# A change to a kernel

A Trainium2 kernel in raw Bass. Each change is traced through the code before it is run; then its result is given, and at the end why.

## The kernel

This version passes the check below. Parts that the changes do not touch are left out, as marked.

~~~python
import concourse.bass as bass
from concourse import mybir
from concourse.alu_op_type import AluOpType as ALU
from contextlib import ExitStack
N, D, E = 3125, 128, 50000
P = 125
T = N // P
CH = 500
NQ = CH // P
NC = N // CH
SC = NC + 1
LANE = 128
ROWS = (4, 4, 4, 4, 3, 3, 3)
FIRST = (0, 4, 8, 12, 16, 19, 22)
CHUNK = [c for c in range(SC) for _ in range(ROWS[c])]
ET = -(-E // LANE)
EG = 4
WIN = 512 // T
NW = -(-N // WIN)
WC = WIN * T
WH = -(-NW // LANE)
ROUND = 1.5 * 2.0 ** 23
S2 = 256
GL, CL = 5, 3
GATES = 3 * S2
# ... lines 26 to 29 left out
SPAN = 3
SB = SPAN * WH
PAD_SRC, PAD_DST = N + 1, -2
BATCH, RD, LEAD = 4, 3, 8
NBATCH = -(-ET // BATCH)
TILES = NBATCH * BATCH
# ... lines 36 to 39 left out
TABLE = ZF * LANE * ZW
# ... lines 41 to 44 left out
RP, RX = 3, 3
assert TABLE >= DUMP + LANE and TABLE >= (N + 3) * N and PAD_SRC * N < DUMP
f32, f16, bf16, i32 = mybir.dt.float32, mybir.dt.float16, mybir.dt.bfloat16, mybir.dt.int32
ACT = mybir.ActivationFunctionType
X = mybir.AxisListType.X
def gnn_kernel(nc, x, src, dst, ew, aW, aA, cW, cB, gW, wih, whh, bih, bhh, l0w, l0b, l1w, l1b,
               w1, b1, w2, b2, out):
    ctx = ExitStack()
    def dram(name, shape, dt=f32):
        return nc.dram_tensor(name, shape, dt).ap()
    WT = dram("WT", (TABLE, 1))
    sD = dram("sD", (1, N))
    digD = dram("digD", (EG * LANE, 8, LANE), f16)
    nearD = dram("nearD", (EG * LANE * LANE, 1))
    scatD = dram("scatD", (LANE, 2, TILES), i32)
    VD = dram("VD", (GL, LANE, 2 * GATES))
    whhD = dram("whhD", (LANE, 2 * GATES))
    l0D = dram("l0D", (LANE, 3 * 256))
    l1D = dram("l1D", (LANE, 2 * LANE))
    w12D = dram("w12D", (LANE, 2 * LANE))
    xhD = dram("xhD", (P, T, D))
    hnD = dram("hnD", (P, T, 2, S2), f16)
    hTD = dram("hTD", (128, 2, N))
    xhTD = dram("xhTD", (128, N))
    x1D = dram("x1D", (P, T, D))
    xh1D = dram("xh1D", (P, T, D))
    x2D = dram("x2D", (P, T, D))
    with ctx:
        def sem(name):
            return ctx.enter_context(nc.semaphore(name))
        banks = ctx.enter_context(nc.psum_tensor("banks", [128, 8, 512], f32))
        PS = [banks[:, i, :] for i in range(8)]
        big = ctx.enter_context(nc.sbuf_tensor("big", [128, T * N // 2 + 1], f32))
        A = big[:].bitcast(f16)[0:P, 0:T * N].rearrange("p (t n) -> p t n", n=N)
        def kept(name, shape, dt=f32):
            return ctx.enter_context(nc.sbuf_tensor(name, shape, dt))
        col = kept("cols", [P, 4, T])
# ... lines 82 to 123 stand in the diff
        size, at = 1, used[0]
        for n in shape[1:]:
            size *= n
        used[0] += -(-size // (2 if dt == f16 else 1))
        assert used[0] <= T * N // 2, name
        v = big[0:shape[0], at:used[0]]
        if dt != f32:
            v = v.bitcast(dt)
        dims = " ".join(f"d{i}" for i in range(1, len(shape)))
        kw = {f"d{i}": shape[i] for i in range(2, len(shape))}
        return v[:, 0:size].rearrange(f"p ({dims}) -> p {dims}", **kw) if len(shape) > 2 else v[:, 0:size]
    return sb
def root(V_, done, y, v, tmp):
    done(V_.tensor_scalar(y.bitcast(i32), v.bitcast(i32), -0.5, float(0x5F3759DF), ALU.mult, ALU.add))
# ... lines 138 to 141 left out
def prepare(nc, sem, PS, big, edges, x, src, dst, ew, aW, aA, gW, wih, whh, l0w, l1w, w1, w2,
            digD, nearD, VD, whhD, l0D, l1D, w12D, xhD):
    with ExitStack() as c:
        sb = pieces(big)
        (ecol, wcol, wp, rank, visits, scol, trow, ident, identh, pairs, nodes, first, place, past, dump) = (edges[n] for n in (
            "ecol", "wcol", "wp", "rank", "visits", "scol", "trow", "ident", "identh", "pairs", "nodes", "first", "place", "past", "dump"))
# ... lines 148 to 182 left out
        xn = sb("xn", [P, T, D])
        h = sb("h", [P, T, D])
        hT = sb("hT", [128, N])
        stats = sb("stats", [P, T, 6])
# ... lines 187 to 205 left out
        loaded, a_in, w_in, g_in, rest_in, eloaded, ew_in, padded, made, chain = (
            sem(s) for s in ("loaded", "a_in", "w_in", "g_in", "rest_in", "eloaded", "ew_in", "padded", "made", "chain"))
        edge_t, edge_c, w_t, w_c, v_t, v_c, v_st = (
            sem(s) for s in ("edge_t", "edge_c", "w_t", "w_c", "v_t", "v_c", "v_st"))
        x_in, u_t, u_c, red_r, outs, cs_out, gathered, found, row_t, row_c, gath_t, gath_c, h_r, ht_t, ht_c, tr_t, tr_c = (
            sem(s) for s in ("x_in", "u_t", "u_c", "red_r", "outs", "cs_out", "gathered", "found", "row_t", "row_c", "gath_t", "gath_c",
                             "h_r", "ht_t", "ht_c", "tr_t", "tr_c"))
        dve_did = sem("dve_did")
        EDGES, CS, ABC, CAND, UPPER, TILES_, ROWS, REP, SCALED, DIGITS, LESS = range(1, 12)
        MADE, ALL = 7, 17
        def runs(nat, rows, cols, tr, per=4):
# ... lines 217 to 240 left out
        XA, xt = 13, x.rearrange("(k p) d -> p k d", p=P)
        assert VSTEPS <= LATE + SC - 1
        with nc.Block() as block:
# ... lines 244 to 313 left out
            def _(pe):
# ... lines 315 to 329 left out
                def feature_row(ch):
# ... lines 331 to 336 left out
                    nc.tensor.matmul(PS[(0, 5)[ch % 2]][0:P + 1, 0:w], ub[:], hT[:, ch * CH:ch * CH + w], start=True, stop=True).then_inc(tr_t, 1)
                pe.wait_ge(made, MADE)
                pe.wait_ge(loaded, 16)
# ... lines 340 to 356 left out
                pe.wait_ge(edge_c, EG)
# ... lines 358 to 376 left out
                for b in range(SPAN):
                    if b >= 2:
                        pe.wait_ge(gath_c, b - 1)
                    for q in range(2):
                        for hf in range(WH):
                            a = (q * WH + hf) * LANE
                            last = nc.tensor.transpose(PS[6 + b % 2][:, a:a + LANE], gath[:, q, b, hf, :], ident[:])
                    last.then_inc(gath_t, 1)
                pe.wait_ge(gath_c, SPAN)
                for ch in range(SC):
# ... lines 387 to 389 left out
                    for q in range(wid(ch) // P):
                        last = nc.tensor.transpose(PS[6 + ch % 2][:, q * P:(q + 1) * P], h[:, ch * NQ + q, :], ident[0:P, 0:P])
# ... lines 392 to 395 left out
                        feature_row(ch - 1)
                feature_row(SC - 1)
            @block.scalar
            def _(act):
# ... lines 400 to 408 stand in the diff
                    nc.scalar.copy(tr[:, b, a * 128:(a + m) * 128], PS[i % 6][:, 0:m * 128]).then_inc(w_c, 1)
                def folded(i):
                    l, j = i // 4, i % 4
                    act.wait_ge(v_t, i + 1)
# ... lines 413 to 416 left out
                    if j == 3:
# ... lines 418 to 420 left out
                        act.dma_start(VD[l], V[:, l % 2, :]).then_inc(v_st, 16)
                def affine(ch):
                    for q in range(wid(ch) // P):
                        j = ch * NQ + q
                        last = nc.scalar.activation(h[:, j, :], xn[:, j, :], ACT.Relu, bias=st[:, 3, j:j + 1], scale=st[:, 2, j:j + 1])
                    last.then_inc(h_r, 1)
                def turned(ch):
                    act.wait_ge(ht_t, ch + 1)
                    nc.scalar.copy(hT[:, ch * CH:ch * CH + wid(ch)], PS[6 + ch % 2][:, 0:wid(ch)]).then_inc(ht_c, 1)
                weights(0)
                for g in range(EG):
                    act.wait_ge(edge_t, g + 1)
                    nc.scalar.copy(ecol[:, :, g * LANE:(g + 1) * LANE], PS[6 + g % 2][:].rearrange("p (a t) -> p a t", a=4)).then_inc(edge_c, 1)
# ... lines 434 to 459 left out
            def _(dve):
                n = [0]
                def done(ins):
                    n[0] += 1
                    ins.then_inc(chain, 1)
                    dve.wait_ge(chain, n[0])
# ... lines 466 to 468 left out
                V_.scalar_tensor_tensor(near1[:], ef[:, 1], float(N), ef[:, 0], ALU.mult, ALU.add).then_inc(dve_did, 1)
# ... lines 470 to 485 left out
                each = lambda a: a[:, :, None].to_broadcast([128, EG, NW])
                bases = base[:, None, :].to_broadcast([128, EG, NW])
# ... lines 488 to 493 left out
                for g in range(1, EG):
# ... lines 495 to 502 left out
                done(V_.tensor_scalar(tmp[:], tmp[:], -ROUND, None, ALU.add))
                V_.tensor_scalar(digit(2), cs[:, :, 1, :], -float(P // 2 + 1), None, ALU.add)
                V_.tensor_scalar(digit(4), tmp[:], -float(DIGIT // 2), None, ALU.add)
                done(V_.scalar_tensor_tensor(tmp[:], tmp[:], -float(DIGIT), ef[:, 1], ALU.mult, ALU.add))
# ... lines 507 to 517 stand in the diff
                done(V_.memset(rows4[:], 0.0))
                done(V_.tensor_scalar(flat[:, 0:NW], red[:, 0, :], -1.0, FAR, ALU.mult, ALU.add))
                done(V_.tensor_scalar(flat[:, 0:NW], flat[:, 0:NW], float(ET - 1), None, ALU.min))
                done(V_.tensor_scalar(flat[:, 2 * LANE:2 * LANE + NW], red[:, 1, :], -1.0, 0.0, ALU.add, ALU.max))
                done(V_.tensor_tensor(rows4[:], rows4[:], ident[:, None, :].to_broadcast([128, 4, LANE]), ALU.mult))
# ... lines 523 to 530 stand in the diff
                left = [a[:].rearrange("p g e -> p (g e)") for a in (near, part)]
                done(V_.tensor_copy(wp[:, :, 0], w))
                for q in range(2):
# ... lines 534 to 539 stand in the diff
                done(V_.tensor_tensor(edge4[:].rearrange("p (a h) e -> p a h e", a=2), edge4[:].rearrange("p (a h) e -> p a h e", a=2),
                                      low[:, None, :, None].to_broadcast([128, 2, WH, LANE]), ALU.subtract))
                done(V_.tensor_scalar(inside[:], edge4[:], 1.0, None, ALU.is_ge))
                done(V_.scalar_tensor_tensor(inside[:], edge4[:], float(WIN * N), inside[:], ALU.is_le, ALU.mult))
                done(V_.tensor_tensor(inside[:], inside[:], lanes[:], ALU.mult))
# ... lines 545 to 574 left out
                dve.wait_ge(gathered, 16 * SB)
# ... lines 576 to 585 left out
                V_.tensor_copy(vis[:, 1, :], PS[0][0:1, WH * LANE:WH * LANE + NW]).then_inc(row_c, 1)
# ... lines 587 to 600 left out
                def rows_of(lo, hi):
                    for ch in range(lo, hi):
                        dve.wait_ge(tr_t, ch + 1)
                        V_.tensor_copy(trow[:, ch * CH:ch * CH + wid(ch)], PS[(0, 5)[ch % 2]][0:P + 1, 0:wid(ch)]).then_inc(tr_c, 1)
                rows_of(0, SC)
def counts(nc, sem, PS, banks, A, edges, sD, digD, scatD, WT):
    with ExitStack() as c:
        def sb(name, shape, dt=f32):
            return c.enter_context(nc.sbuf_tensor(name, shape, dt))
        scol, trow, comb, sib, keyc, wc, wp, rank, wcol, visits, pairs, nodes, first, place, past, dump = (edges[n] for n in (
# ... lines 611 to 619 left out
        (oh_made, win_r, win_out, late_r, x_made, x_prod, x_added, gap_r, eq_r, eq_used, outs, chain, dve_did) = (sem("w_" + n) for n in names)
        d_in = [sem(f"w_d{i}") for i in range(RD)]
# ... lines 622 to 627 left out
        assert sum(len(v) for v in due.values()) == NBATCH and NBATCH * BATCH == TILES and TILES <= 512
        def rest(eng, window):
            end = eng.value_load(visits[0:1, 3, 0:1], min_val=1, max_val=NW - 1)
# ... lines 631 to 637 left out
        with nc.Block() as block:
# ... lines 639 to 656 left out
            def _(dve):
# ... lines 658 to 667 left out
                def done(ins):
                    n[0] += 1
                    ins.then_inc(chain, 1)
                    dve.wait_ge(chain, n[0])
# ... lines 672 to 678 left out
                V_.tensor_tensor(scat[:, 0, :], wc[:, 0:nt], keyc[:, 0:nt], ALU.add).then_inc(dve_did, 1)
                dve.wait_ge(win_out, NW)
                dve.wait_ge(win_r, NW)
# ... lines 682 to 699 left out
            def _(act):
                def same(b):
# ... lines 702 to 704 left out
                    nc.scalar.activation(eq[:, b % 2].rearrange("p t e -> p (t e)"), PS[2 + b % 2][:], ACT.Relu, bias=1.0, scale=2.0).then_inc(eq_r, 1)
                for w in range(NW):
                    act.wait_ge(win_r, w + 1)
                    nc.scalar.copy(A[:, :, cols(w)], PS[w % 2][0:P, 0:width(w)].rearrange("p (n a) -> p a n", a=T)).then_inc(win_out, 1)
# ... lines 709 to 711 left out
            def _(pe):
                def gap(b):
                    pe.wait_ge(d_in[b % RD], 32 * (b // RD) + 32)
# ... lines 715 to 741 left out
                def more(w, n):
                    v0, v1 = span(pe, w)
                    with pe.Fori(v0, v1) as v:
                        pe.wait_ge(x_made, v + 1)
                        nc.tensor.matmul(PS[0][0:P, 0:WC], ohs[:, 0, 0], ohp[:, 0, 0], start=True, stop=True).then_inc(x_prod, 1)
                rest(pe, more)
class Done:
    def __init__(self, eng, sem):
        self.eng, self.sem, self.n = eng, sem, 0
    def __call__(self, ins, start=None):
        self.n += 1
        ins.then_inc(self.sem, 1)
        self.eng.wait_ge(self.sem, self.n if start is None else start + self.n)
def scatter(nc, pool, sems, lists, scatD, WT, first, end):
    got, added = sems
    stage = (0, SPLIT).index(first)
    pool.dma_start(lists[:], scatD[:, :, first:end]).then_inc(got, 16)
    pool.wait_ge(got, 16 * stage + 16)
    for t in range(first, end):
        nc.gpsimd.indirect_dma_start(out=WT, out_offset=bass.IndirectOffsetOnAxis(ap=lists[:, 0, t - first:t - first + 1], axis=0),
# ... lines 762 to 782 stand in the diff
        stats = sb("stats", [P, NQ, 6])
        mv = sb("mv", [P, NQ, 2])
        rs = sb("rsa", [P, 4, NQ])
# ... lines 786 to 796 stand in the diff
        segs = [list(range(FIRST[g], FIRST[g] + ROWS[g])) for g in range(SC)]
        steps = [(ch, g) for ch in range(SC) for g in range(SC)]
        units, cells = {}, {}
        for s, (ch, g) in enumerate(steps):
# ... lines 801 to 804 left out
        unit_list, cell_list = list(units), list(cells)
# ... lines 806 to 815 left out
        def cols(g):
            return slice(FIRST[g] * P, (FIRST[g] + ROWS[g]) * P)
        with nc.Block() as block:
            @block.sync
            def _(sp):
                sp.dma_start(W[:], aW).then_inc(loaded, 16)
                def fetch(s):
                    g = steps[s][1]
                    if s >= RX:
                        sp.wait_ge(mm_r, cells_of(s - RX)[-1] + 1)
                    sp.dma_start(xh[:, s % RX, 0:len(segs[g]), :], xhD[:, segs[g][0]:segs[g][-1] + 1, :]).then_inc(xh_in[s % RX], 16)
                def residual(ch):
                    if ch:
                        sp.wait_ge(xh_r, ch)
                        sp.wait_ge(x1_out, 16 * ch)
                    sp.dma_start(t[:, 0:rows[ch], :], xt[:, FIRST[ch]:FIRST[ch] + rows[ch], :]).then_inc(x_in, 16)
                def stores(ch):
                    tiles = slice(FIRST[ch], FIRST[ch] + rows[ch])
                    sp.wait_ge(x1_r, ch + 1)
                    sp.dma_start(x1D[:, tiles, :], t[:, 0:rows[ch], :]).then_inc(x1_out, 16)
                def normed(ch):
                    tiles = slice(FIRST[ch], FIRST[ch] + rows[ch])
                    sp.wait_ge(xh_r, ch + 1)
                    sp.dma_start(xh1D[:, tiles, :], y[:, 0:rows[ch], :]).then_inc(xh_out, 16)
                def clear(i):
                    sp.dma_start(WT[i * (LANE * ZW):(i + 1) * (LANE * ZW), :].rearrange("(p a w) o -> p a (w o)", p=LANE, w=ZN),
                                 zero[:].to_broadcast([128, ZW // ZN, ZN])).then_inc(zeros, 16)
                sp.wait_ge(zero_r, 1)
# ... lines 844 to 846 left out
                for s, (ch, g) in enumerate(steps):
# ... lines 848 to 855 left out
                    if s % 2 and 18 + s // 2 < ZF:
                        clear(18 + s // 2)
                    if ch and g == 5:
                        stores(ch - 1)
# ... lines 860 to 869 stand in the diff
                nc.gpsimd.memset(zero[:], 0.0).then_inc(zero_r, 1)
                nc.gpsimd.memset(far[:], BIG).then_inc(made, 1)
                nc.gpsimd.memset(oneh[:], 1.0).then_inc(made, 1)
                g_ = nc.gpsimd
                dn = Done(pool, pchain)
                dn(g_.memset(nhalf[:], -0.5))
                def inverse_root(y_, v, tmp):
                    dn(g_.tensor_tensor(y_, v, nhalf[:].to_broadcast([P, v.shape[1]]), ALU.pow))
# ... lines 878 to 880 left out
                def factors(ch):
                    k = rows[ch]
                    v, y_, tmp, nb = (rs[:, i, 0:k] for i in range(4))
                    pool.wait_ge(var_r, ch + 1)
                    if ch:
                        pool.wait_ge(xh_r, ch)
# ... lines 887 to 890 left out
                    g_.tensor_tensor(nb, tmp, y_, ALU.mult).then_inc(rs_r, 1)
                for ch in range(SC):
                    if not ch:
                        pool.wait_ge(deg_c, 1)
# ... lines 895 to 899 left out
            def _(act):
                act.wait_ge(made, 2)
                def shrink(s):
                    g = steps[s][1]
                    if s >= 2:
                        act.wait_ge(l_r, units_to(s - 2))
                    nc.scalar.activation(half[:, s % 2, 0:len(segs[g]) * P], trow[:, cols(g)], ACT.Copy, scale=ALPHA).then_inc(al_r, 1)
                shrink(0)
                for a in range(T):
                    if a >= 2:
                        act.wait_ge(mx_r, a - 1)
                    nc.scalar.activation(neg[:, a % 2, :], A[:, a, :], ACT.Relu, scale=-BIG, bias=far[:]).then_inc(neg_r, 1)
                shrink(1)
                act.wait_ge(mx_r, T + 1)
                def expo(s, q):
                    ch, g = steps[s]
                    w = len(segs[g]) * P
                    act.wait_ge(l_r, units[s, q] + 1)
                    nc.scalar.activation(slot(s, q)[:, 0:w], slot(s, q)[:, 0:w], ACT.Exp,
                                         bias=mx[:, 2, FIRST[ch] + q:FIRST[ch] + q + 1]).then_inc(e_r, 1)
                def evac(e):
                    act.wait_ge(tp_r, e + 1)
                    if e >= RP:
                        act.wait_ge(mm_r, e - RP + 1)
                    nc.scalar.copy(PT[:, e % RP, 0:width(e)], bank(e)[0:P, 0:width(e)]).then_inc(ev_r, 1)
                def turned(ch):
                    act.wait_ge(mm_r, cells[ch, T - 1] + 1)
                    if ch:
                        act.wait_ge(x1_r, ch)
                    nc.scalar.copy(hT[:, 0:rows[ch] * P], PS[ch % 2][:, 0:rows[ch] * P]).then_inc(hT_r, 1)
                def smooth(ch):
                    act.wait_ge(y_r, ch + 1)
# ... lines 932 to 940 stand in the diff
                        expo(s, q)
                        if q == 0 and s and s + 1 < len(steps):
                            shrink(s + 1)
                        if q == 1 and s:
# ... lines 945 to 961 left out
            def _(pe):
# ... lines 963 to 968 left out
                pe.wait_ge(loaded, 16)
                def product(e):
                    ch, j = cell_list[e]
                    s = ch * SC + CHUNK[j]
                    pe.wait_ge(xh_in[s % RX], 16 * (s // RX) + 16)
                    if ch >= 2 and j == 0:
                        pe.wait_ge(hT_r, ch - 1)
                    pe.wait_ge(ev_r, e + 1)
                    nc.tensor.matmul(PS[ch % 2][:, 0:width(e)], xh[:, s % RX, j - FIRST[CHUNK[j]], :], PT[:, e % RP, 0:width(e)],
                                     start=(j == 0), stop=(j == T - 1)).then_inc(mm_r, 1)
                def outer(ch):
                    pe.wait_ge(hT_r, ch + 1)
                    if ch:
                        pe.wait_ge(y_r, ch)
                    for q in range(rows[ch]):
                        last = nc.tensor.matmul(PS[6][0:P, q * D:(q + 1) * D], hT[:, q * P:(q + 1) * P], W[:], start=True, stop=True)
                    last.then_inc(o_r, 1)
# ... lines 986 to 1003 left out
            def _(dve):
# ... lines 1005 to 1013 left out
                s_, top, lift, m = col[:, 0, :], mx[:, 0, :], mx[:, 1, :], mx[:, 2, :]
# ... lines 1015 to 1017 left out
                V_.scalar_tensor_tensor(m, s_, ALPHA, m, ALU.mult, ALU.subtract).then_inc(mx_r, 1)
                dn(V_.tensor_scalar(lift, s_, 1.0 - ALPHA, None, ALU.mult))
                dve.wait_ge(mx_r, T + 1)
                def logit(s, q):
# ... lines 1022 to 1027 left out
                    V_.scalar_tensor_tensor(slot(s, q)[:, 0:w], trow[:, cols(g)], lift[:, FIRST[ch] + q:FIRST[ch] + q + 1],
                                            half[:, s % 2, 0:w], ALU.add, ALU.max).then_inc(l_r, 1)
# ... lines 1030 to 1042 left out
                def scale(ch):
                    k = rows[ch]
                    dve.wait_ge(o_r, ch + 1)
                    if ch:
                        dve.wait_ge(xh_out, 16 * ch)
                    V_.tensor_tensor(y[:, 0:k, :], PS[6][0:P, 0:k * D].rearrange("p (k d) -> p k d", d=D),
                                     den[:, FIRST[ch]:FIRST[ch] + k][:, :, None].to_broadcast([P, k, D]), ALU.mult).then_inc(y_r, 1)
                def shape(ch):
                    k = rows[ch]
                    o, e, x_ = y[:, 0:k, :], e_[:, 0:k, :], t[:, 0:k, :]
                    dve.wait_ge(exp_r, ch + 1)
                    dve.wait_ge(x_in, 16 * ch + 16)
                    dn(V_.tensor_scalar(e, e, 1.0, -1.0, ALU.min, ALU.add))
                    dn(V_.scalar_tensor_tensor(x_, o, 0.0, x_, ALU.max, ALU.add))
                    V_.tensor_tensor(x_, x_, e, ALU.add).then_inc(x1_r, 1)
                    dve.wait_ge(x1_r, ch + 1)
                    for q in range(k):
                        V_.bn_stats(stats[:, q, :], t[:, q, :]).then_inc(chain, 1)
                        dn.n += 1
                    dve.wait_ge(chain, dn.n)
                    if ch:
                        dve.wait_ge(rs_r, ch)
                    for q in range(k):
                        last = V_.bn_aggr(mv[:, q, :], stats[:, q, :])
                    last.then_inc(var_r, 1)
                u = 0
                for s, (ch, g) in enumerate(steps):
# ... lines 1070 to 1074 left out
                    if ch:
                        if g == 1:
                            share(ch - 1)
                        if g == 3:
                            scale(ch - 1)
                        if g == 4:
                            shape(ch - 1)
                    if s == 2:
                        dve.wait_ge(deg_r, 1)
                        V_.tensor_scalar(col[:, 1, :], PS[7][0:P, 0:T], 1.0, None, ALU.add).then_inc(deg_c, 1)
                weigh(u - 1)
# ... lines 1086 to 1092 stand in the diff
        lists1 = sb("lists1", [128, 2, SPLIT], i32)
        words = feat[:].rearrange("p t a d -> p (t a d)")
        xr = words.bitcast(f32).rearrange("p (a t d) -> p a t d", a=2, t=T)[:, 0]
        x2 = words.bitcast(f32).rearrange("p (a t d) -> p a t d", a=2, t=T)[:, 1]
        pair, odd = (words.rearrange("p (a t h d) -> p a t h d", a=2, t=T, h=2)[:, i] for i in range(2))
        G = (sb("G1", [P, T, 2, D], f16)[:], odd)
        aT = sb("aT1", [128, CH])
        W = sb("cWs", [128, CL, D])
        bias = sb("cBs", [P, CL, D])
        y = sb("y1", [P, NQ, D])
        n = sb("n1", [P, NQ, D])
        h = sb("h1", [P, NQ, D])
        hs = sb("hs1", [128, 2, CH])
# ... lines 1106 to 1119 stand in the diff
        tiles_of = lambda s: slice(s % SC * NQ, s % SC * NQ + k_of(s))
        count = lambda s, second: s + 1 if s < B0 else B0 + 2 * (s - B0) + 1 + second
        with nc.Block() as block:
            @block.gpsimd
            def _(pool):
# ... lines 1125 to 1133 stand in the diff
                    sp.dma_start(x2D[:, tiles_of(s), :], x2[:, tiles_of(s), :]).then_inc(x2_out, 16)
                def turned_out(s):
                    ch = s - B0
                    w = k_of(s) * P
                    sp.wait_ge(hs_r, ch + 1)
                    for to in (hTD[:, 0, ch * CH:ch * CH + w], xhTD[:, ch * CH:ch * CH + w]):
# ... lines 1140 to 1150 left out
            def _(pe):
                def outer(s):
                    k, l = k_of(s), s // SC
                    pe.wait_ge(aT_r, s + 1)
                    if s >= 2:
                        pe.wait_ge(y_r, s - 1)
                    for q in range(k):
                        last = nc.tensor.matmul(PS[2 + s % 2][0:P, q * D:(q + 1) * D], aT[:, q * P:(q + 1) * P], W[:, l, :], start=True, stop=True)
                    last.then_inc(o_r, 1)
                def turn(s):
                    ch = s - B0
                    pe.wait_ge(n_r, count(s, 1))
# ... lines 1163 to 1167 left out
                for s in range(S):
                    l, ch = divmod(s, SC)
                    w, g = k_of(s) * P, G[l % 2]
                    if s >= 2:
                        pe.wait_ge(aT_r, s - 1)
                    for j in range(T):
                        if not ch and j % NQ == 0:
                            pe.wait_ge(g_r, SC * l + j // NQ + 1)
# ... lines 1176 to 1178 left out
                        if j == 7 and s:
                            if s == 1:
                                pe.wait_ge(loaded, 32)
# ... lines 1182 to 1188 left out
                    last.then_inc(agg_r, 1)
# ... lines 1190 to 1194 left out
            def _(act):
                act.dma_start(W[:], cW.rearrange("l p d -> p l d")).then_inc(loaded, 16)
                act.dma_start(bias[:], cB.rearrange("(o l) d -> o l d", o=1).to_broadcast([P, CL, D])).then_inc(loaded, 16)
                def high(to, t):
                    nc.scalar.activation(to[:, t, 0, :], xr[:, t, :], ACT.Identity, scale=col[:, 3, t:t + 1]).then_inc(hi_r, 1)
# ... lines 1200 to 1203 left out
                def norm1(s):
                    act.wait_ge(nb_r, count(s, 0))
                    for q in range(k_of(s)):
                        last = nc.scalar.activation(n[:, q, :], y[:, q, :], ACT.Identity, bias=st[:, 0, 3, q:q + 1], scale=st[:, 0, 2, q:q + 1])
                    last.then_inc(n_r, 1)
                def norm2(s):
                    act.wait_ge(nb_r, count(s, 1))
# ... lines 1211 to 1213 left out
                    for q in range(k_of(s)):
                        last = nc.scalar.activation(h[:, q, :], x2[:, s % SC * NQ + q, :], ACT.Relu, bias=st[:, 1, 3, q:q + 1], scale=st[:, 1, 2, q:q + 1])
                    last.then_inc(n_r, 1)
                    act.wait_ge(n_r, count(s, 1))
                    nc.scalar.activation(pair[:, tiles_of(s), 0, :], h[:, 0:k_of(s), :], ACT.Copy, scale=UP).then_inc(hi_r, 1)
                def out(s):
                    ch = s - B0
                    act.wait_ge(tr_r, ch + 1)
                    if ch >= 2:
# ... lines 1223 to 1231 stand in the diff
                    l, ch = divmod(s, SC)
                    w = k_of(s) * P
                    act.wait_ge(agg_r, s + 1)
                    if s:
                        act.wait_ge(o_r, s)
                    nc.scalar.activation(aT[:, 0:w], PS[s % 2][:, 0:w], ACT.Copy, scale=1.0 / UP).then_inc(aT_r, 1)
                    act.wait_ge(y_r, s + 1)
                    nc.scalar.activation(y[:, 0:k_of(s), :], y[:, 0:k_of(s), :], ACT.Relu).then_inc(rl_r, 1)
                    if ch and l < CL - 1:
                        highs(s - 1)
                    if ch and l == CL - 1:
# ... lines 1243 to 1246 left out
                    if ch == SC - 1 and l < CL - 1:
# ... lines 1248 to 1253 left out
            def _(dve):
# ... lines 1255 to 1258 left out
                def lows(s):
                    l, ch = divmod(s, SC)
                    dve.wait_ge(hi_r, T + l * T + ch * NQ + k_of(s))
                    for q in range(k_of(s)):
                        last = low(G[(l + 1) % 2], ch * NQ + q)
                    last.then_inc(g_r, 1)
                def front(s):
                    k, l, ch = k_of(s), s // SC, s % SC
                    dve.wait_ge(o_r, s + 1)
                    if s:
                        dve.wait_ge(n_r, count(s - 1, 0))
# ... lines 1270 to 1272 left out
                    last.then_inc(y_r, 1)
                def spread(v, s, second):
                    for q in range(k_of(s)):
                        last = V_.bn_stats(stats[:, q, :], v[:, q, :])
                    dn(last)
                    for q in range(k_of(s)):
                        last = V_.bn_aggr(mv[:, second, q, :], stats[:, q, :])
                    dn(last)
                    V_.tensor_scalar(st[:, second, 0, 0:k_of(s)], mv[:, second, 0:k_of(s), 1], EPS, None, ALU.add).then_inc(var_r, 1)
                def scales(s, second):
                    k = k_of(s)
                    var, sd, inv, nb = (st[:, second, i, 0:k] for i in range(4))
                    dve.wait_ge(var_r, count(s, second))
                    root(V_, dn, inv, var, sd)
                    V_.scalar_tensor_tensor(nb, mv[:, second, 0:k, 0], -1.0, inv, ALU.mult, ALU.mult).then_inc(nb_r, 1)
                def total(s):
                    v = xr[:, tiles_of(s), :]
                    dve.wait_ge(n_r, count(s, 0))
                    V_.tensor_tensor(v, v, n[:, 0:k_of(s), :], ALU.add).then_inc(x_r, 1)
                    dve.wait_ge(x_r, s + 1)
                    if s >= B0:
# ... lines 1294 to 1296 left out
                        spread(u, s, 1)
                def pairs(s):
                    i = s - B0
                    dve.wait_ge(hi_r, T * CL + i + 1)
                    V_.scalar_tensor_tensor(pair[:, tiles_of(s), 1, :], h[:, 0:k_of(s), :], UP, pair[:, tiles_of(s), 0, :],
# ... lines 1302 to 1310 stand in the diff
                dve.wait_ge(loaded, 32)
                for s in range(S):
                    l, ch = divmod(s, SC)
                    front(s)
                    if ch:
                        total(s - 1)
                    dve.wait_ge(rl_r, s + 1)
                    spread(y, s, 0)
                    if ch and l < CL - 1:
                        lows(s - 1)
                    if ch and l == CL - 1:
                        scales(s - 1, 1)
                    scales(s, 0)
                    if ch and l == CL - 1:
                        pairs(s - 1)
                    if ch == SC - 1:
                        total(s)
                        if l < CL - 1:
# ... lines 1329 to 1332 left out
def recurrent(nc, sem, PS, bih, bhh, l0b, l1b, b1, b2, out, scat_sems, scatD, WT, VD, whhD, l0D, l1D, w12D, x2D, xhTD, hnD, hTD,
              big, A, ident, feat):
    with ExitStack() as c:
        def sb(name, shape, dt=f32):
            return c.enter_context(nc.sbuf_tensor(name, shape, dt))
        lists2 = sb("lists2", [128, 2, ET - SPLIT], i32)
        G = feat
# ... lines 1340 to 1350 left out
        (loaded, Ga_in, Gb_in, V_in, H_in, agg_r, aT_r, gate_r, curve_r, state_r, hn_out, tr_r, hi_r, lo_r, st_out, bs_r) = (sem("g_" + n) for n in names)
        rows = (4, 4, 4, 4, 3, 3, 3)
        first = (0, 4, 8, 12, 16, 19, 22)
# ... lines 1354 to 1362 left out
        r_r, z_r, n_r = (lambda m, i=i: 3 * m + i for i in range(1, 4))
        u1, u2, d_r, dz_r, hn_r = (lambda m, i=i: 5 * m + i for i in range(1, 6))
        RING, HR = 5, 3
        tb = pieces(big)
        L0, L1, W = tb("L0", [128, 3, 256]), tb("L1", [128, 2, 128]), tb("W3", [128, 2, D])
        bl0, bl1 = tb("bl0", [128, 2]), tb("bl1", [128, 1])
        bb, ones = tb("bb", [2, NQ, D]), tb("ones", [2, P])
        hT = tb("hT3", [128, HR, 2, CH])
# ... lines 1371 to 1374 left out
        xc = tb("xc3", [P, T, D])
        x3T = tb("x3T", [128, N])
        st = tb("st3", [P, 4, NQ])
        stats = tb("stats3", [P, NQ, 6])
# ... lines 1379 to 1385 left out
        (dense_in, x3_in, m0, a0, m1, a1, tr, x_r, chain, nb_r, xh_r, t2, t2c,
         agg, a_r, b_r, o_g, o_r, out0, out1, w_used, small, o1) = (sem("t_" + n) for n in names)
        w_in = [sem(f"t_w{i}") for i in range(RING)]
        h_in = [sem(f"t_h{i}") for i in range(HR)]
# ... lines 1390 to 1393 left out
        with nc.Block() as block:
# ... lines 1395 to 1716 left out
            def _(dve):
# ... lines 1718 to 1722 left out
                def low(l, ch, hf):
# ... lines 1724 to 1727 left out
                    if ch >= KEPT:
                        hi, to = (G[:, first[ch]:first[ch] + k, part, hf * 128:(hf + 1) * 128] for part in range(2))
                    else:
                        hi, to = stg[:, 0:k, 0, :], stg[:, 0:k, 1, :]
# ... lines 1732 to 1822 left out
~~~

## The check

Each version is built for the chip and then run in the instruction-level simulator with its race detector on. The run must end, and the outputs must be finite and agree with the reference within bounds. A version can fail by a data race, a semaphore race, a deadlock, NaN or inf, wrong values, a read of memory that it has not written, or a refusal by the build. The simulator fills memory that was never written with NaN and refuses most reads of bytes that still belong to an earlier tile. The race detector takes semaphore waits and drains, with what follows from them, as order. Queue order serves between TensorE's matmuls and transposes, except in the row-tile case below; on another engine it does not order a compute instruction's write after an earlier compute instruction's read, whatever the distance. It also counts as data races, when nothing orders them, two engines on one PSUM bank and 32-partition quadrant, reads included; two matmuls from different row tiles of one tiling mode into one bank and quadrant; and two Pool instructions in which different Q7 cores both read or both write the same 16 partitions, the cores being counted from each operand's start partition. A wait on an engine's compute instruction covers its earlier compute instructions. Most reads of SBUF or PSUM bytes last written under another tensor's name are refused, padding included.

## Change 1, to the kernel above

~~~diff
--- before.py
+++ after.py
@@ -82,42 +82,43 @@
         ident = kept("ident", [128, 128])
         identh = kept("identh", [128, 128], f16)
         scat_sems = [sem("scat_" + n) for n in ("got", "added")]
-        with ExitStack() as c0:
-            trow = c0.enter_context(nc.sbuf_tensor("trow", [P + 1, N], f32))
-            with ExitStack() as c:
-                def sb(name, shape, dt=f32):
-                    return c.enter_context(nc.sbuf_tensor(name, shape, dt))
-                ecol = sb("ecol", [128, 4, EG * LANE])
-                edges = dict(
-                    ecol=ecol,
-                    comb=ecol[:, 0],
-                    sib=ecol[:, 1],
-                    keyc=ecol[:, 2],
-                    wc=ecol[:, 3],
-                    wp=sb("wp", [128, EG * LANE, 4], bf16),
-                    rank=sb("rank", [128, 1], i32),
-                    wcol=sb("wcol", [128, 2, SB * LANE]),
-                    visits=sb("visits", [1, 4, 160], i32),
-                    pairs=sb("pairs", [128, WC], f16),
-                    nodes=sb("nodes", [128, P], f16),
-                    first=sb("first", [128, NW]),
-                    place=sb("place", [128, EG * LANE]),
-                    past=sb("past", [128, NW]),
-                    dump=sb("dump", [128, 1]),
-                    rows=sb("rows", [8, RD, BATCH, 2, LANE], f16),
-                    scol=col[:, 0, :],
-                    trow=trow,
-                    ident=ident,
-                    identh=identh)
-                prepare(nc, sem, PS, big, edges, x, src, dst, ew, aW, aA, gW, wih, whh, l0w, l1w, w1, w2,
-                        digD, nearD, VD, whhD, l0D, l1D, w12D, xhD)
-                counts(nc, sem, PS, banks, A, edges, sD, digD, scatD, WT)
-            attention(nc, sem, PS, x, aW, xhD, x1D, xh1D, A, trow[0:P], ident, identh, col, scat_sems, scatD, WT)
-        with ExitStack() as c1:
-            feat = c1.enter_context(nc.sbuf_tensor("feat", [P, T, 2, S2], f16))
-            convolutions(nc, sem, PS, cW, cB, scat_sems, scatD, WT, xh1D, x1D, x2D, hTD, xhTD, A, ident, identh, col, feat)
-            recurrent(nc, sem, PS, bih, bhh, l0b, l1b, b1, b2, out, scat_sems, scatD, WT, VD, whhD, l0D, l1D, w12D, x2D, xhTD, hnD, hTD,
-                      big, A, ident, feat)
+        landed = [sem("early_" + n) for n in ("a", "b", "c", "d", "x1_out")]
+        room = kept("room", [128, 2, T * D])
+        trow = room[0:P + 1, 0, 0:N]
+        with ExitStack() as c:
+            def sb(name, shape, dt=f32):
+                return c.enter_context(nc.sbuf_tensor(name, shape, dt))
+            ecol = room[:, 1, 0:4 * EG * LANE].rearrange("p (i e) -> p i e", i=4)
+            edges = dict(
+                ecol=ecol,
+                comb=ecol[:, 0],
+                sib=ecol[:, 1],
+                keyc=ecol[:, 2],
+                wc=ecol[:, 3],
+                wp=room[:, 1, 4 * EG * LANE:6 * EG * LANE].bitcast(bf16).rearrange("p (e i) -> p e i", i=4),
+                rank=sb("rank", [128, 1], i32),
+                wcol=sb("wcol", [128, 2, SB * LANE]),
+                visits=sb("visits", [1, 4, 160], i32),
+                pairs=sb("pairs", [128, WC], f16),
+                nodes=sb("nodes", [128, P], f16),
+                first=sb("first", [128, NW]),
+                place=sb("place", [128, EG * LANE]),
+                past=sb("past", [128, NW]),
+                dump=sb("dump", [128, 1]),
+                rows=sb("rows", [8, RD, BATCH, 2, LANE], f16),
+                scol=col[:, 0, :],
+                trow=trow,
+                ident=ident,
+                identh=identh)
+            prepare(nc, sem, PS, big, edges, x, src, dst, ew, aW, aA, gW, wih, whh, l0w, l1w, w1, w2,
+                    digD, nearD, VD, whhD, l0D, l1D, w12D, xhD)
+            counts(nc, sem, PS, banks, A, edges, sD, digD, scatD, WT)
+        attention(nc, sem, PS, x, aW, xhD, x1D, xh1D, A, trow[0:P], ident, identh, col, scat_sems, scatD, WT,
+                  room, landed)
+        feat = room[0:P].rearrange("p h n -> p (h n)").bitcast(f16).rearrange("p (t a d) -> p t a d", a=2, d=S2)
+        convolutions(nc, sem, PS, cW, cB, scat_sems, scatD, WT, x1D, x2D, hTD, xhTD, A, ident, identh, col, feat, landed)
+        recurrent(nc, sem, PS, bih, bhh, l0b, l1b, b1, b2, out, scat_sems, scatD, WT, VD, whhD, l0D, l1D, w12D, x2D, xhTD, hnD, hTD,
+                  big, A, ident, feat)
 def pieces(big):
     used = [0]
     def sb(name, shape, dt=f32):
@@ -400,9 +401,9 @@
                 loads(act, src, ei[:, 0], eloaded)
                 act.dma_start(aWN[:, 0, :], aW).then_inc(loaded, 16)
                 act.dma_start(acol[:], aA.rearrange("(h p) o -> p (h o)", p=128), allow_slow_non_contiguous=True).then_inc(a_in, 16)
+                act.dma_start(xn[:, XA:T], xt[:, XA:T]).then_inc(x_in, 16)
                 act.wait_ge(dve_did, EDGES)
                 act.dma_start(nearD.rearrange("(g t e) o -> t g (e o)", g=EG, t=LANE), near1[:]).then_inc(cs_out, 16)
-                act.dma_start(xn[:, XA:T], xt[:, XA:T]).then_inc(x_in, 16)
                 def weights(i):
                     nat, tr, b, a, m = jobs[i]
                     act.wait_ge(w_t, i + 1)
@@ -507,11 +508,6 @@
                 done(V_.tensor_scalar(digit(5), tmp[:], -float(DIGIT // 2), None, ALU.add))
                 done(V_.scalar_tensor_tensor(tmp[:], cs[:, :, 1, :], -1.0, ef[:, 0], ALU.mult, ALU.add))
                 V_.tensor_scalar(digit(3), tmp[:], 1.0 / P, 1.0 / P - T // 2, ALU.mult, ALU.add).then_inc(dve_did, 1)
-                def spread(lo, hi):
-                    for j in range(lo, hi):
-                        V_.bn_stats(stats[:, j, :], xn[:, j, :])
-                dve.wait_ge(x_in, 32)
-                spread(0, 5)
                 dve.wait_ge(red_r, 1)
                 V_.memset(nil[:], 0.0)
                 flat = rows4[:].rearrange("p a e -> p (a e)")
@@ -523,8 +519,6 @@
                 done(V_.tensor_reduce(tl[:], rows4[:], X, ALU.add))
                 V_.tensor_copy(tli[:], tl[:]).then_inc(dve_did, 1)
                 done(V_.tensor_scalar(tl[:], tl[:], float(LANE), None, ALU.mult))
-                spread(5, T - 1)
-                done(V_.bn_stats(stats[:, T - 1, :], xn[:, T - 1, :]))
                 dve.wait_ge(edge_c, EG)
                 w = ecol[:, 3]
                 V_.tensor_copy(wp[:, :, 3], rank[:].bitcast(f32).to_broadcast([128, EG * LANE]))
@@ -534,6 +528,10 @@
                     done(V_.tensor_tensor(left[q], w, wp[:, :, q], ALU.subtract))
                     w = left[q]
                     done(V_.tensor_copy(wp[:, :, q + 1], w))
+                dve.wait_ge(x_in, 32)
+                for j in range(T):
+                    last = V_.bn_stats(stats[:, j, :], xn[:, j, :])
+                done(last)
                 dve.wait_ge(made, ALL)
                 done(V_.tensor_scalar(low[:], low[:], float(WIN * N), -1.0, ALU.mult, ALU.add))
                 dve.wait_ge(found, 64)
@@ -762,21 +760,25 @@
                                      in_=lists[:, 1, t - first:t - first + 1].bitcast(f32), in_offset=None,
                                      compute_op=ALU.add).then_inc(added, 16)
         pool.wait_ge(added, 16 * (t + 1))
-def attention(nc, sem, PS, x, aW, xhD, x1D, xh1D, A, trow, ident, identh, col, scat_sems, scatD, WT):
+GROUPS = ((0, 0, 2 * NQ), (1, 2 * NQ, 4 * NQ), (2, 4 * NQ, FIRST[SC - 1]))
+def attention(nc, sem, PS, x, aW, xhD, x1D, xh1D, A, trow, ident, identh, col, scat_sems, scatD, WT, room, landed):
     with ExitStack() as c:
         def sb(name, shape, dt=f32):
             return c.enter_context(nc.sbuf_tensor(name, shape, dt))
         zero = sb("zero0", [128, 1, ZN])
-        z = sb("z", [P, 2 * NQ, CH])
-        half = sb("half", [P, 2, CH])
-        XB, TB, HB = RX * NQ * D, RP * CH, NQ * D
-        work = sb("work", [128, XB + TB + 3 * HB])
-        xh = work[0:P, 0:XB].rearrange("p (r k d) -> p r k d", r=RX, d=D)
-        PT = work[0:P, XB:XB + TB].rearrange("p (r n) -> p r n", r=RP)
-        hT = work[:, XB + TB:XB + TB + CH]
-        e_, y, t = (work[0:P, XB + TB + i * HB:XB + TB + (i + 1) * HB].rearrange("p (k d) -> p k d", d=D) for i in range(3))
-        junk = work[0:P, 0:N]
-        W = sb("aWs", [128, D])
+        ZB, XB, TB, HB = 2 * NQ * CH, RX * NQ * D, RP * CH, NQ * D
+        work = sb("work", [P, ZB + XB + 2 * HB])
+        z = work[:, 0:ZB].rearrange("p (u n) -> p u n", n=CH)
+        xh = work[:, ZB:ZB + XB].rearrange("p (r k d) -> p r k d", r=RX, d=D)
+        y, t = (work[:, ZB + XB + i * HB:ZB + XB + (i + 1) * HB].rearrange("p (k d) -> p k d", d=D) for i in range(2))
+        junk = work[:, N:2 * N]
+        early = room[0:P, 0, :].rearrange("p (t d) -> p t d", d=D)
+        spare = room[:, 1, :]
+        half = spare[0:P, 0:2 * CH].rearrange("p (h n) -> p h n", h=2)
+        PT = spare[0:P, 2 * CH:2 * CH + TB].rearrange("p (r n) -> p r n", r=RP)
+        both = spare[:, 2 * CH + TB:2 * CH + TB + HB]
+        hT, e_ = both[:, 0:CH], both[0:P].rearrange("p (k d) -> p k d", d=D)
+        W = spare[:, 2 * CH + TB + HB:2 * CH + TB + HB + D]
         mx = sb("mx", [P, 4, T])
         part = sb("part", [P, T, SC])
         den = sb("den", [P, T])
@@ -786,11 +788,12 @@
         far = sb("far", [P, 1])
         nhalf = sb("nhalf", [P, 1])
         oneh = sb("oneh", [P, 1], f16)
-        neg = z[:].rearrange("p u n -> p (u n)").bitcast(f16)[:, 0:2 * N].rearrange("p (h n) -> p h n", h=2)
+        neg = work[:, 0:N].bitcast(f16).rearrange("p (h n) -> p h n", h=2)
         names = ("made", "loaded", "neg_r", "mx_r", "deg_r", "al_r", "l_r", "e_r", "p_r", "tp_r", "ev_r",
-                 "mm_r", "hT_r", "o_r", "y_r", "exp_r", "x_in", "x1_r", "x1_out", "var_r", "rs_r", "deg_c", "xh_r", "xh_out", "chain", "pchain", "zero_r", "zeros")
+                 "mm_r", "hT_r", "o_r", "y_r", "exp_r", "x_in", "x1_r", "var_r", "rs_r", "deg_c", "xh_r", "xh_out", "chain", "pchain", "zero_r", "zeros")
         (made, loaded, neg_r, mx_r, deg_r, al_r, l_r, e_r, p_r, tp_r, ev_r,
-         mm_r, hT_r, o_r, y_r, exp_r, x_in, x1_r, x1_out, var_r, rs_r, deg_c, xh_r, xh_out, chain, pchain, zero_r, zeros) = (sem("a0_" + n) for n in names)
+         mm_r, hT_r, o_r, y_r, exp_r, x_in, x1_r, var_r, rs_r, deg_c, xh_r, xh_out, chain, pchain, zero_r, zeros) = (sem("a0_" + n) for n in names)
+        x1_out = landed[4]
         xh_in = [sem(f"a0_xh{i}") for i in range(RX)]
         xt = x.rearrange("(k p) d -> p k d", p=P)
         rows = ROWS
@@ -860,10 +863,11 @@
                     if ch and g == 6:
                         normed(ch - 1)
                         residual(ch)
+                sp.wait_ge(l_r, len(unit_list))
+                for s_, lo, hi in GROUPS:
+                    sp.wait_ge(xh_out, 16 * (CHUNK[hi - 1] + 1))
+                    sp.dma_start(early[:, lo:hi, :], xh1D[:, lo:hi, :]).then_inc(landed[s_], 16)
                 stores(SC - 1)
-                normed(SC - 1)
-                sp.wait_ge(x1_out, 16 * SC)
-                sp.wait_ge(xh_out, 16 * SC)
                 sp.wait_ge(zeros, 16 * ZF)
             @block.gpsimd
             def _(pool):
@@ -932,9 +936,11 @@
                     nc.scalar.activation(e_[:, 0:rows[ch], :], y[:, 0:rows[ch], :], ACT.Exp).then_inc(exp_r, 1)
                 def affine(ch):
                     act.wait_ge(rs_r, ch + 1)
+                    end = ch == SC - 1
                     for q in range(rows[ch]):
-                        last = nc.scalar.activation(y[:, q, :], t[:, q, :], ACT.Relu, bias=rs[:, 3, q:q + 1], scale=rs[:, 1, q:q + 1])
-                    last.then_inc(xh_r, 1)
+                        last = nc.scalar.activation(early[:, FIRST[ch] + q, :] if end else y[:, q, :], t[:, q, :], ACT.Relu,
+                                                    bias=rs[:, 3, q:q + 1], scale=rs[:, 1, q:q + 1])
+                    last.then_inc(landed[3] if end else xh_r, 1)
                 late = []
                 for s, (ch, g) in enumerate(steps):
                     for q in range(rows[ch]):
@@ -1086,7 +1092,7 @@
                 share(SC - 1)
                 scale(SC - 1)
                 shape(SC - 1)
-def convolutions(nc, sem, PS, cW, cB, scat_sems, scatD, WT, xh1D, x1D, x2D, hTD, xhTD, A, ident, identh, col, feat):
+def convolutions(nc, sem, PS, cW, cB, scat_sems, scatD, WT, x1D, x2D, hTD, xhTD, A, ident, identh, col, feat, landed):
     with ExitStack() as c:
         def sb(name, shape, dt=f32):
             return c.enter_context(nc.sbuf_tensor(name, shape, dt))
@@ -1106,14 +1112,12 @@
         stats = sb("stats1", [P, NQ, 6])
         mv = sb("mv1", [P, 2, NQ, 2])
         st = sb("st1", [P, 2, 4, NQ])
-        names = ("loaded", "xa", "xb", "xc", "hi_r", "g_r", "agg_r", "aT_r", "o_r", "y_r", "rl_r", "var_r", "nb_r", "n_r",
+        names = ("loaded", "hi_r", "g_r", "agg_r", "aT_r", "o_r", "y_r", "rl_r", "var_r", "nb_r", "n_r",
                  "x_r", "chain", "x1_in", "x2_out", "pair_r", "tr_r", "hs_r", "hs_out0", "hs_out1")
-        (loaded, xa, xb, xc, hi_r, g_r, agg_r, aT_r, o_r, y_r, rl_r, var_r, nb_r, n_r,
+        (loaded, hi_r, g_r, agg_r, aT_r, o_r, y_r, rl_r, var_r, nb_r, n_r,
          x_r, chain, x1_in, x2_out, pair_r, tr_r, hs_r, hs_out0, hs_out1) = (sem("c_" + i) for i in names)
         hs_out = (hs_out0, hs_out1)
-        x_in = (xa, xb, xb, xc, xc, xc, xc)
-        groups = ((xa, 0, NQ), (xb, NQ, 3 * NQ), (xc, 3 * NQ, T))
-        assert CL == 3 and SC == len(x_in)
+        assert CL == 3
         S, B0 = CL * SC, (CL - 1) * SC
         rows = [min(NQ, T - ch * NQ) for ch in range(SC)]
         k_of = lambda s: rows[s % SC]
@@ -1125,9 +1129,8 @@
                 scatter(nc, pool, scat_sems, lists1, scatD, WT, 0, SPLIT)
             @block.sync
             def _(sp):
-                for s_, lo, hi in groups:
-                    sp.dma_start(xr[:, lo:hi], xh1D[:, lo:hi]).then_inc(s_, 16)
                 sp.wait_ge(agg_r, B0)
+                sp.wait_ge(landed[4], 16 * SC)
                 sp.dma_start(x2, x1D).then_inc(x1_in, 16)
                 def rows_out(s):
                     sp.wait_ge(var_r, count(s, 1))
@@ -1223,9 +1226,11 @@
                         act.wait_ge(hs_out[ch % 2], 32 * (ch // 2))
                     nc.scalar.copy(hs[:, ch % 2, 0:k_of(s) * P], PS[4 + ch % 2][:, 0:k_of(s) * P]).then_inc(hs_r, 1)
                 for ch in range(SC):
-                    for s_, lo, hi in groups:
+                    for s_, lo, hi in GROUPS:
                         if lo == ch * NQ:
-                            act.wait_ge(s_, 16)
+                            act.wait_ge(landed[s_], 16)
+                    if ch == FIRST[SC - 1] // NQ:
+                        act.wait_ge(landed[3], 1)
                     for q in range(rows[ch]):
                         high(G[0], ch * NQ + q)
                 for s in range(S):
@@ -1302,9 +1307,11 @@
                                             ALU.mult, ALU.subtract).then_inc(pair_r, 1)
                 for ch in range(SC):
                     dve.wait_ge(hi_r, ch * NQ + rows[ch])
-                    for s_, lo, hi in groups:
+                    for s_, lo, hi in GROUPS:
                         if lo == ch * NQ:
-                            dve.wait_ge(s_, 16)
+                            dve.wait_ge(landed[s_], 16)
+                    if ch == FIRST[SC - 1] // NQ:
+                        dve.wait_ge(landed[3], 1)
                     for q in range(rows[ch]):
                         last = low(G[0], ch * NQ + q)
                     last.then_inc(g_r, 1)
~~~

### Trace

1. The diff, hunk by hunk.
- Top level: `trow`, `ecol`, `wp` and `feat` become views of one kept tensor `room` [128, 2, 3200] fp32. Five new semaphores `landed` span two blocks.
- `prepare`, ScalarE: the load of `xn[:, XA:T]` (`x_in`) moves ahead of the `dve_did` wait.
- `prepare`, VectorE: `spread` and its `x_in` wait are removed, and the 25 `bn_stats` run later behind `x_in >= 32`.
- `attention` buffers: `z`, `xh`, `y`, `t`, `junk`, `neg` sit in `work`. `half`, `PT`, `hT`, `e_`, `W` sit in `room[:, 1]`, `hT` and `e_` share bytes, and `early` is `room[0:P, 0]`. `x1_out` becomes `landed[4]`.
- `attention`, sync tail: three loads `xh1D` to `early`. `normed(SC - 1)` and the final waits on `x1_out` and `xh_out` are removed.
- `affine`: the last chunk writes `early` and increments `landed[3]`.
- `convolutions`: the `xr` loads are removed, a wait `landed[4] >= 112` precedes the `x1D` read, and ScalarE and VectorE wait on `landed`.

2. Do the views fit `room`? Each half holds 3200 words. `trow` takes 3125. `ecol` takes 0..2048 of half 1, and `wp` takes 2048..3072, which is 2048 bf16 = 512 × 4. In `attention`, `half` is 0..1000, `PT` 1000..2500, `both` 2500..3012 and `W` 3012..3140, under 3200. `feat` is 12800 f16 = 25 × 2 × 256. `xr` is `a = 0` of `words`, so it is half 0, the same bytes and the same (t d) layout as `early`. All start at partition 0 on 4-byte offsets. Since all are views of `room`, no read meets another tensor's name.

3. Space in `attention`. Before: trow 3125 + z 4000 + half 1000 + work (1536 + 1500 + 1536 = 4572) + W 128 = 12825 words. After: room 6400 + work (4000 + 1536 + 1024 = 6560) = 12960 words. The growth is 135 words, 540 bytes. In `prepare`, 3125 + 2048 + 1024 = 6197 words become 6400, a growth of 812 bytes. `ZN` is not printed, so a total cannot be formed.

4. `prepare`. Both loads of `xn` still raise `x_in` to 32, the full count, and VectorE waits for 32 before the first `bn_stats`. `done(last)` covers all 25. The ScalarE load writes `xn`, a piece of `big` with no earlier user, so the dropped order behind `dve_did` guarded nothing there. The readers of `stats` lie in the left-out lines after 545, behind the new position.

5. `neg` and `junk`. `neg` is words 0..3125 of `work`, inside `z` as before. `junk` is 3125..6250: the end of `z`, all of `xh` (4000..5536), `y` (5536..6048) and 202 words of `t`. The old `junk` covered `xh`, `PT` and 89 words of `hT`, but not `y` or `t`. Can a load of `t` by `residual(0)` cross a `junk` write? The `junk` writes and the call of `residual(0)` are in left-out lines 844 to 855 and 1005 to 1013. `z` is first written after `dve.wait_ge(mx_r, T + 1)`, and `y` in `scale`, later on the same engine behind semaphore waits.

6. `hT` and `e_` share words 2500..3000 of half 1. The order for one chunk:
- `turned(ch)` writes `hT` after `act.wait_ge(x1_r, ch)`. `x1_r` is raised by `tensor_tensor(x_, x_, e, ALU.add)`, the last read of `e_` in `shape(ch - 1)`.
- `outer(ch)` reads `hT` after `hT_r >= ch + 1` and raises `o_r`.
- `scale(ch)` waits `o_r >= ch + 1` and raises `y_r`.
- `smooth(ch)` waits `y_r >= ch + 1` before writing `e_`.
Both directions are therefore chained, for ch = 0, 3 and 6 alike. Every column of `hT` that `outer` reads is rewritten by `turned` on 128 partitions.

7. `early` overwrites `trow`. The readers in the printed lines are `logit` on VectorE and `shrink` on ScalarE. `sp.wait_ge(l_r, len(unit_list))` covers every `logit`. The last `logit` reads `half` slot 0, written by `shrink(48)`, so it needs `al_r`; that wait is in left-out lines 1022 to 1027. With it, all `shrink` reads precede the loads. `affine(6)` writes tiles 22..24, words 2816..3200. It waits on `rs_r >= 7`, which follows `var_r >= 7` from `shape(6)`, and that increment covers the earlier `logit` instructions.

8. The waits on `xh_out`. The groups are (0, 0, 8), (1, 8, 16), (2, 16, 22). `CHUNK[7] = 1`, `CHUNK[15] = 3` and `CHUNK[21] = 5` give 32, 64 and 96. `normed(0..5)` are issued at `g == 6` of ch = 1..6, for a total of 96, so each value is reachable. Can 32 be met by mixed increments of two stores? `normed(c + 1)` waits `xh_r >= c + 2`, which follows `affine(c + 1)`, `shape(c + 1)` and `scale(c + 1)`, and `scale(c + 1)` waits `xh_out >= 16 * (c + 1)`. Only one store is in flight at a time, so each multiple of 16 names one store. The loads cover tiles 0..21 of `xh1D`, exactly what chunks 0..5 stored.

9. Deadlock in the tail? `normed(5)` and `residual(6)` are issued at s = 48, before the `l_r` wait. The remaining `logit` work needs nothing further from the sync queue in the printed lines. `xh_r` now ends at 6. The printed waits are `residual(6)` at 6, `factors(6)` at 6 and `normed(5)` at 6, and none asks for 7.

10. Removed waits. `xh_out >= 112` goes with `normed(6)`, and the new wait for 96 confirms the last store. `x1_out >= 112` also goes. `stores(6)` issues `dma_start(x1D[:, tiles, :], t[:, 0:rows[ch], :])`, reading `t` at words 6048..6432 of `work`, and the block ends with only `sp.wait_ge(zeros, 16 * ZF)` behind it. The Trainium skill's page "DMA: Bandwidth & Descriptors" states that only the full completion increment shows a transfer has finished, so the end of the issuing queue does not.

11. Who touches those bytes next? `work` is freed, and `convolutions` allocates from the same base after `room`. In `attention`, `t` starts `ZN` + 6048 words above that base. In `convolutions`, `lists1` takes 2·`SPLIT` words, `G1` 3200, `aT1` 500, `cWs` 384, `cBs` 384, `y1`, `n1`, `h1` 512 each and `hs1` 1000, a total of 7004 + 2·`SPLIT`. `SPLIT` and `ZN` are not printed. With d = 2·`SPLIT` − `ZN`, `hs1` spans 6004 + d..7004 + d and `h1` spans 5492 + d..6004 + d. `SPLIT` is below ET = 391.
- If `t` falls on `h1` or `hs1`: these are written from s = 14. `norm2` follows `spread(u, s, 1)` on `x2`, which needs the load issued after `sp.wait_ge(landed[4], 16 * SC)`, and `hs` follows `norm2`. That case is ordered.
- If d exceeds 556 or lies far below −556, `t` reaches `n1` or the small stats tiles, written at s = 0 with no such order. The printed lines do not fix d.

12. `convolutions` waits. ScalarE and VectorE wait `landed[0]` at ch 0, `landed[1]` at ch 2 (lo 8) and `landed[2]` at ch 4 (lo 16). `landed[3]` is waited at ch = 22 // 4 = 5, whose tiles 20..23 are the first to include tile 22, and ch 6 reads tile 24 afterwards. Each semaphore has one source, at 16 or 1. The `x1D` read is behind 112, the full count of seven stores. Half 1 of `room` is first written as `odd` after the block boundary, when `W`, `PT` and `e_` are finished.

13. Weighing. No printed line gives a certain fault. The shared `hT`/`e_` bytes, the overwrite of `trow` and the `xh_out` counts all close on quoted waits. The riskiest new access is the `stores(6)` read of `t` left in flight across the block boundary. It is closed by `sp.wait_ge(landed[4], 16 * SC)` provided the bytes fall on `h1` or `hs1`, which holds for a wide range of d. The `junk` overlap with `t` comes second. If either is open, the failure is a data race. The forecast is a pass.

Verdict before the run: it passes the check (chance of passing: 66 in 100).

### Result

The version passed the check. It also gave the right result on a Trainium2 chip.

## Why change 1 passed

A near version read memory that it had not written, or went out of bounds:

~~~text
RuntimeError: Attempt to read data for sbuf tensor feat (id: 43) accessed memory that's potentially conflicting with
  - room (line 87, 
~~~

From that version to this one (the hunks that bear on the fault; 3 others are left out):

~~~diff
--- before.py
+++ after.py
@@ -83,43 +83,41 @@
         identh = kept("identh", [128, 128], f16)
         scat_sems = [sem("scat_" + n) for n in ("got", "added")]
-        landed = [sem("early_" + n) for n in ("a", "b", "c", "d")]
-        with ExitStack() as c0:
-            room = c0.enter_context(nc.sbuf_tensor("room", [P + 1, T * D], f32))
-            trow = room[:, 0:N]
-            with ExitStack() as c:
-                def sb(name, shape, dt=f32):
-                    return c.enter_context(nc.sbuf_tensor(name, shape, dt))
-                ecol = sb("ecol", [128, 4, EG * LANE])
-                edges = dict(
-                    ecol=ecol,
-                    comb=ecol[:, 0],
-                    sib=ecol[:, 1],
-                    keyc=ecol[:, 2],
-                    wc=ecol[:, 3],
-                    wp=sb("wp", [128, EG * LANE, 4], bf16),
-                    rank=sb("rank", [128, 1], i32),
-                    wcol=sb("wcol", [128, 2, SB * LANE]),
-                    visits=sb("visits", [1, 4, 160], i32),
-                    pairs=sb("pairs", [128, WC], f16),
-                    nodes=sb("nodes", [128, P], f16),
-                    first=sb("first", [128, NW]),
-                    place=sb("place", [128, EG * LANE]),
-                    past=sb("past", [128, NW]),
-                    dump=sb("dump", [128, 1]),
-                    rows=sb("rows", [8, RD, BATCH, 2, LANE], f16),
-                    scol=col[:, 0, :],
-                    trow=trow,
-                    ident=ident,
-                    identh=identh)
-                prepare(nc, sem, PS, big, edges, x, src, dst, ew, aW, aA, gW, wih, whh, l0w, l1w, w1, w2,
-                        digD, nearD, VD, whhD, l0D, l1D, w12D, xhD)
-                counts(nc, sem, PS, banks, A, edges, sD, digD, scatD, WT)
-            attention(nc, sem, PS, x, aW, xhD, x1D, xh1D, A, trow[0:P], ident, identh, col, scat_sems, scatD, WT,
-                      room[0:P, :].rearrange("p (t d) -> p t d", d=D), landed)
-        with ExitStack() as c1:
-            feat = c1.enter_context(nc.sbuf_tensor("feat", [P, T, 2, S2], f16))
-            convolutions(nc, sem, PS, cW, cB, scat_sems, scatD, WT, x1D, x2D, hTD, xhTD, A, ident, identh, col, feat, landed)
-            recurrent(nc, sem, PS, bih, bhh, l0b, l1b, b1, b2, out, scat_sems, scatD, WT, VD, whhD, l0D, l1D, w12D, x2D, xhTD, hnD, hTD,
-                      big, A, ident, feat)
+        landed = [sem("early_" + n) for n in ("a", "b", "c", "d", "x1_out")]
+        room = kept("room", [128, 2, T * D])
+        trow = room[0:P + 1, 0, 0:N]
+        with ExitStack() as c:
+            def sb(name, shape, dt=f32):
+                return c.enter_context(nc.sbuf_tensor(name, shape, dt))
+            ecol = room[:, 1, 0:4 * EG * LANE].rearrange("p (i e) -> p i e", i=4)
+            edges = dict(
+                ecol=ecol,
+                comb=ecol[:, 0],
+                sib=ecol[:, 1],
+                keyc=ecol[:, 2],
+                wc=ecol[:, 3],
+                wp=room[:, 1, 4 * EG * LANE:6 * EG * LANE].bitcast(bf16).rearrange("p (e i) -> p e i", i=4),
+                rank=sb("rank", [128, 1], i32),
+                wcol=sb("wcol", [128, 2, SB * LANE]),
+                visits=sb("visits", [1, 4, 160], i32),
+                pairs=sb("pairs", [128, WC], f16),
+                nodes=sb("nodes", [128, P], f16),
+                first=sb("first", [128, NW]),
+                place=sb("place", [128, EG * LANE]),
+                past=sb("past", [128, NW]),
+                dump=sb("dump", [128, 1]),
+                rows=sb("rows", [8, RD, BATCH, 2, LANE], f16),
+                scol=col[:, 0, :],
+                trow=trow,
+                ident=ident,
+                identh=identh)
+            prepare(nc, sem, PS, big, edges, x, src, dst, ew, aW, aA, gW, wih, whh, l0w, l1w, w1, w2,
+                    digD, nearD, VD, whhD, l0D, l1D, w12D, xhD)
+            counts(nc, sem, PS, banks, A, edges, sD, digD, scatD, WT)
+        attention(nc, sem, PS, x, aW, xhD, x1D, xh1D, A, trow[0:P], ident, identh, col, scat_sems, scatD, WT,
+                  room, landed)
+        feat = room[0:P].rearrange("p h n -> p (h n)").bitcast(f16).rearrange("p (t a d) -> p t a d", a=2, d=S2)
+        convolutions(nc, sem, PS, cW, cB, scat_sems, scatD, WT, x1D, x2D, hTD, xhTD, A, ident, identh, col, feat, landed)
+        recurrent(nc, sem, PS, bih, bhh, l0b, l1b, b1, b2, out, scat_sems, scatD, WT, VD, whhD, l0D, l1D, w12D, x2D, xhTD, hnD, hTD,
+                  big, A, ident, feat)
 def pieces(big):
     used = [0]
@@ -764,19 +762,22 @@
         pool.wait_ge(added, 16 * (t + 1))
 GROUPS = ((0, 0, 2 * NQ), (1, 2 * NQ, 4 * NQ), (2, 4 * NQ, FIRST[SC - 1]))
-def attention(nc, sem, PS, x, aW, xhD, x1D, xh1D, A, trow, ident, identh, col, scat_sems, scatD, WT, early, landed):
+def attention(nc, sem, PS, x, aW, xhD, x1D, xh1D, A, trow, ident, identh, col, scat_sems, scatD, WT, room, landed):
     with ExitStack() as c:
         def sb(name, shape, dt=f32):
             return c.enter_context(nc.sbuf_tensor(name, shape, dt))
         zero = sb("zero0", [128, 1, ZN])
-        z = sb("z", [P, 2 * NQ, CH])
-        half = sb("half", [P, 2, CH])
-        XB, TB, HB = RX * NQ * D, RP * CH, NQ * D
-        work = sb("work", [128, XB + TB + 3 * HB])
-        xh = work[0:P, 0:XB].rearrange("p (r k d) -> p r k d", r=RX, d=D)
-        PT = work[0:P, XB:XB + TB].rearrange("p (r n) -> p r n", r=RP)
-        hT = work[:, XB + TB:XB + TB + CH]
-        e_, y, t = (work[0:P, XB + TB + i * HB:XB + TB + (i + 1) * HB].rearrange("p (k d) -> p k d", d=D) for i in range(3))
-        junk = work[0:P, 0:N]
-        W = sb("aWs", [128, D])
+        ZB, XB, TB, HB = 2 * NQ * CH, RX * NQ * D, RP * CH, NQ * D
+        work = sb("work", [P, ZB + XB + 2 * HB])
+        z = work[:, 0:ZB].rearrange("p (u n) -> p u n", n=CH)
+        xh = work[:, ZB:ZB + XB].rearrange("p (r k d) -> p r k d", r=RX, d=D)
+        y, t = (work[:, ZB + XB + i * HB:ZB + XB + (i + 1) * HB].rearrange("p (k d) -> p k d", d=D) for i in range(2))
+        junk = work[:, N:2 * N]
+        early = room[0:P, 0, :].rearrange("p (t d) -> p t d", d=D)
+        spare = room[:, 1, :]
+        half = spare[0:P, 0:2 * CH].rearrange("p (h n) -> p h n", h=2)
+        PT = spare[0:P, 2 * CH:2 * CH + TB].rearrange("p (r n) -> p r n", r=RP)
+        both = spare[:, 2 * CH + TB:2 * CH + TB + HB]
+        hT, e_ = both[:, 0:CH], both[0:P].rearrange("p (k d) -> p k d", d=D)
+        W = spare[:, 2 * CH + TB + HB:2 * CH + TB + HB + D]
         mx = sb("mx", [P, 4, T])
         part = sb("part", [P, T, SC])
~~~

The change fills the input of `convolutions` while `attention` is still running. The three loads from `xh1D` and the last `affine` write `early`, and `high` later reads those bytes as `xr`, a view of `feat`. That hand-over is where it could most easily break.

The deciding rule comes from the check and the message: most reads of bytes last written under another tensor's name are refused. In the near version `room` was freed with its `ExitStack`, and `feat` was a new `nc.sbuf_tensor("feat", [P, T, 2, S2], f16)` over the same bytes. The message names this pair, a read of `feat` conflicting with `room`; the reader is likely `high` or `low` on `xr`. The original kernel also allocated `feat` anew, but loaded `xr[:, lo:hi]` from `xh1D` under that name before reading.

Here `room = kept("room", [128, 2, T * D])` outlives both blocks, and `feat = room[0:P].rearrange(...)` is a view of it. Half 0 holds 25 × 128 = 3200 words, the same bytes for `early` and `xr`. Order comes from `sp.wait_ge(l_r, len(unit_list))` before `trow` is overwritten and from the `landed` waits before the reads. The near version on a chip: not run; it would depend on `feat` landing at `room`'s address.

The trace in hindsight. Step 2 decided it: `early` and `xr` are the same 3200 words of `room` under one name. Step 11 is loose in one number: `t` first reaches the stats tiles once 7004 + d falls under 6432, at d below −572, which is only 16 words below −556.

Steps 5 and 7 rested on left-out lines (the `junk` writes, the `al_r` wait in `logit`), and steps 3 and 11 lacked `ZN` and `SPLIT`. The pass settles these for the check: the space fits, and the detector reported no race on `junk` over `t` or on the `stores(6)` read left in flight. Step 13 ranked that store as the riskiest access; the near version does not test it, since it failed on the `feat` read, its `landed` had no `x1_out`, and its sync tail is not printed.

To carry over. When a change writes SBUF data in one block for a later block to read, check that the writer and the reader are views of one tensor that stays allocated, with matching offsets and layout. A read through a new tensor of bytes last written under a freed tensor's name is in most cases refused by the check.
